# A change to a kernel

A Trainium2 kernel in raw Bass. Each change is traced through the code before it is run; then its result is given, and at the end why.

## The inputs

From the reference program:

~~~python
kernel_name = 'mk_adaln_d1_jaxref_r8_85358e'
_drawn_inputs = setup_inputs
def setup_inputs(seed: int=0):
    np.random.seed(seed)
    _w = jnp.asarray
    def _L0_attn_setup():
        import jax, jax.numpy as jnp
        import numpy as np
        B, T, D = (4, 256, 128)
        key = jax.random.key(seed)
        kx, kq, kk, kv = jax.random.split(key, 4)
        scale = 1.0 / np.sqrt(D)
        return {'x': jax.random.normal(kx, (B, T, D), dtype=jnp.float32), 'Wq': jax.random.normal(kq, (D, D), dtype=jnp.float32) * scale, 'Wk': jax.random.normal(kk, (D, D), dtype=jnp.float32) * scale, 'Wv': jax.random.normal(kv, (D, D), dtype=jnp.float32) * scale}
    _L0_attn_in = _L0_attn_setup()
    def _L0_ffn_setup():
        import jax, jax.numpy as jnp
        import numpy as np
        D = 128
        H = 256
        E = 8
        TOP_K = 2
        N_SHARED = 1
        B, S = (2, 128)
        key = jax.random.key(seed)
        ks = jax.random.split(key, 12)
        sc = 0.02
        return {'hidden': jax.random.normal(ks[0], (B, S, D), jnp.float32), 'router_w': jax.random.normal(ks[1], (D, E), jnp.float32) * sc, 'router_b': jnp.zeros((E,), jnp.float32), 'sw1': jax.random.normal(ks[2], (D, H), jnp.float32) * sc, 'sb1': jnp.zeros((H,), jnp.float32), 'sw2': jax.random.normal(ks[3], (H, D), jnp.float32) * sc, 'sb2': jnp.zeros((D,), jnp.float32), 'rw1': jax.random.normal(ks[4], (E, D, H), jnp.float32) * sc, 'rb1': jnp.zeros((E, H), jnp.float32), 'rw2': jax.random.normal(ks[5], (E, H, D), jnp.float32) * sc, 'rb2': jnp.zeros((E, D), jnp.float32)}
    _L0_ffn_in = _L0_ffn_setup()
    _L0_c = _w((lambda *s: np.random.randn(*s).astype(np.float32) * 0.05)(4, 128))
    _L0_wmod = _w((lambda *s: np.random.randn(*s).astype(np.float32) * 0.05)(128, 6 * 128) * 128 ** (-0.5))
    _d = {'L0_attn_x': _L0_attn_in['x'], 'L0_attn_Wq': _L0_attn_in['Wq'], 'L0_attn_Wk': _L0_attn_in['Wk'], 'L0_attn_Wv': _L0_attn_in['Wv'], 'L0_ffn_router_w': _L0_ffn_in['router_w'], 'L0_ffn_router_b': _L0_ffn_in['router_b'], 'L0_ffn_sw1': _L0_ffn_in['sw1'], 'L0_ffn_sb1': _L0_ffn_in['sb1'], 'L0_ffn_sw2': _L0_ffn_in['sw2'], 'L0_ffn_sb2': _L0_ffn_in['sb2'], 'L0_ffn_rw1': _L0_ffn_in['rw1'], 'L0_ffn_rb1': _L0_ffn_in['rb1'], 'L0_ffn_rw2': _L0_ffn_in['rw2'], 'L0_ffn_rb2': _L0_ffn_in['rb2'], 'L0_c': _L0_c, 'L0_wmod': _L0_wmod}
    _x0 = _d['L0_attn_x']
    _d['L0_attn_x'] = jax.random.normal(jax.random.fold_in(jax.random.key(seed), 1), (4, 512, 128), dtype=_x0.dtype)
    del _x0
    return _d
def setup_inputs(seed=0):
    import zlib
    import numpy as np
    out = dict(_drawn_inputs(seed))
    spreads = {'L0_ffn_router_b': (0.0, 0.8),
     'L0_ffn_sb1': (0.0, 0.8),
     'L0_ffn_sb2': (0.0, 0.287),
     'L0_ffn_rb1': (0.0, 0.8),
     'L0_ffn_rb2': (0.0, 0.8)}
    factors = {'L0_ffn_router_w': 8.0,
     'L0_ffn_sw1': 6.067,
     'L0_ffn_sw2': 5.556,
     'L0_ffn_rw1': 8.0,
     'L0_ffn_rw2': 8.0}
    for name, (base, spread) in spreads.items():
        noise = np.random.default_rng([zlib.crc32(name.encode()), seed]).standard_normal(out[name].shape)
        drawn = base * np.exp(spread * noise) if base else spread * noise
        out[name] = jnp.asarray(drawn.astype(out[name].dtype))
    for name, factor in factors.items():
        out[name] = (out[name] * factor).astype(out[name].dtype)
    return out
~~~

## The kernel

This version passes the check below. Parts that the changes do not touch are left out, as marked.

~~~python
import concourse.bass as bass
from concourse import mybir
from contextlib import ExitStack
import math
F32 = mybir.dt.float32
F32R = mybir.dt.float32r
ALU = mybir.AluOpType
ACT = mybir.ActivationFunctionType
AX = mybir.AxisListType
P = 128
EPS = 1e-5
def adaln_attention_moe(nc, x, early, late, router_b, w1, w2, rb2, out):
    B, S, D = x.shape
    T = S // P
    E = rb2.shape[0]
    NE = E + 1
    HC = w1.shape[2] // P
    NK = NE * HC
    assert D == P and S == 512 and w1.shape[1] == NE
    SCALE = float(D) ** -0.5
    HB = 2
    HT = T // HB
    U = B * HB
    KW = 64 + E
    WHOLE = 96
    H2_LATE = ((B - 2, 1), (B - 1, 5))
    LOGITS_LATE = ((B - 2, 4), (B - 1, 8))
    AHEAD = 4
    ROUTE_STEPS = 18
    ROUTE_ATTENTION = (7, 6)
    ROUTE_AT = (3, 0)
    WT_AT = (12, 12)
    with ExitStack() as ctx:
        def sb(name, shape, dt=F32):
            return ctx.enter_context(nc.sbuf_tensor(name, shape, dt))
        def sem(name):
            return ctx.enter_context(nc.semaphore(name))
        def full(t):
            return t.bitcast(F32)
        early_sb = sb("early_sb", [P, early.shape[1]])
# ... lines 41 to 55 left out
        order = sb("order", [P, E])
# ... lines 57 to 69 left out
        SA, CA, SB, CB, GA, GB = range(6)
        IN_WMOD = (0, 1, 3, 4, 2, 5)
# ... lines 72 to 89 left out
        x1_sb = sb("x1_sb", [P, B, T, D])
        stats = sb("stats", [P, 2, B, T, 6])
        mv = sb("mv", [P, 2, B, T, 2])
        ve = sb("ve", [P, 2, B, T])
        rstd = sb("rstd", [P, 2, B, T])
# ... lines 95 to 103 left out
        n_mid = sb("n_mid", [P, T, D])
        p_sb = sb("p_sb", [P, T, S])
        pt_sb = sb("pt_sb", [P, HB, T, HT * P])
        ct = sb("ct", [P, HT * P])
        n2_sb = sb("n2_sb", [P, T, D])
        lg = sb("lg", [P, B, T, E])
        lmax = sb("lmax", [P, B, T])
        le = sb("le", [P, B, T, E])
        ex = sb("ex", [P, B, T, E])
        es = sb("es", [P, T])
        er = sb("er", [P, T])
        pr = sb("pr", [P, T, E])
        pr_left = sb("pr_left", [P, T, E])
        top = sb("top", [P, T])
        is_top = sb("is_top", [P, T, E])
        first_of = sb("first_of", [P, T])
        chosen = sb("chosen", [P, 2, T, E])
        wt = sb("wt", [P, T, E])
        wst = sb("wst", [P, T, WHOLE + E])
        wt_t = sb("wt_t", [KW, 2, S], F32R)
        wt_rows = sb("wt_rows", [WHOLE + E, 2, S])
        wb_even = sb("wb_even", [P, E, S])
        wb = (wb_even, w_sb[:, 0:E * S].rearrange("p (e s) -> p e s", e=E))
        wt_dram = nc.dram_tensor("wt_dram", [B, E, S], F32).ap()
        h2 = sb("h2", [P, 2, S])
        h2_hi = sb("h2_hi", [P, B, S], F32R)
        h2_lo = sb("h2_lo", [P, B, S], F32R)
        SL = 4
# ... lines 132 to 137 left out
        bank = [ctx.enter_context(nc.psum_tensor(f"bank{i}", [P, 512], F32)) for i in range(8)]
        s_ps, t_ps = bank[0:2], bank[2:4]
        a_ps, q_ps, c_ps, o_ps = bank[4:8]
        hid_ps = bank[0:AHEAD]
        acc_ps = bank[6:8]
        y_last_ps = (a_ps, q_ps)
        early_in = sem("early_in")
        x_in = [sem(f"x_in{b}") for b in range(B)]
        late_in = sem("late_in")
        small_in = sem("small_in")
        w1_in = sem("w1_in")
        w2_in = sem("w2_in")
        stored = [sem(f"stored{i}") for i in range(2)]
# ... lines 151 to 196 left out
        var_eps2_ready = sem("var_eps2_ready")
        rstd2_ready = sem("rstd2_ready")
        n2_ready = sem("n2_ready")
        n2_transposed = sem("n2_transposed")
        h2_ready = sem("h2_ready")
        h2_hi_ready = sem("h2_hi_ready")
        h2_lo_ready = sem("h2_lo_ready")
# ... lines 204 to 209 left out
        wst_ready = sem("wst_ready")
        wst_transposed = sem("wst_transposed")
        wt_rows_ready = sem("wt_rows_ready")
        wt_t_ready = sem("wt_t_ready")
# ... lines 214 to 223 left out
        out_ready = sem("out_ready")
        block = ctx.enter_context(nc.Block())
        def q_pieces(b):
            return ((q_ps[:, 0:P], slice(0, P)), (c_ps[:, P:S], slice(P, S))) if b == 0 else ((q_ps[:], slice(0, S)),)
        def q_count(b, n):
            return b + 1 + (n if b == 0 else 1)
        def weighed(K):
            b, k = divmod(K, NK)
            return b * (NK - HC) + max(0, k + 1 - HC)
        @block.sync
        def _(sp):
            def load_x(b):
                sp.dma_start(x_sb[:, b], x[b].rearrange("(p t) d -> p t d", t=T)).then_inc(x_in[b], 16)
            load_x(0)
            sp.dma_start(early_sb[:], early).then_inc(early_in, 16)
            sp.dma_start(late_sb[:], late).then_inc(late_in, 16)
            for b in range(1, B):
                load_x(b)
            sp.dma_start(w1_sb, w1).then_inc(w1_in, 16)
            sp.dma_start(w2_sb, w2).then_inc(w2_in, 16)
            sp.wait_ge(consts_ready, 6)
            for q in (0, 32, 64):
                sp.dma_start(rb2_sb[q:q + E, :], rb2).then_inc(small_in, 16)
            sp.dma_start(rb_sb[:], router_b.to_broadcast([P, E])).then_inc(small_in, 16)
            def spread_weights(b):
                sp.wait_ge(wt_rows_ready, b + 1)
                sp.dma_start(wt_dram[b], wt_rows[WHOLE:WHOLE + E, b % 2]).then_inc(wt_stored, 16)
                sp.wait_ge(wt_stored, 16 * (b + 1))
                if b == 1:
                    sp.wait_ge(w_lo_ready, NE)
                for e in range(1, NE):
                    if b:
                        sp.wait_ge(wb_in[e], 16 * b)
                    if b >= 2:
                        sp.wait_ge(weighed_ready, (b - 1) * (NK - HC) - (NE - 1 - e) * HC)
                    sp.dma_start(wb[b % 2][:, e - 1], wt_dram[b, e - 1:e].to_broadcast([P, S])).then_inc(wb_in[e], 16)
            def store(b):
                sp.wait_ge(out_ready, b + 1)
                sp.dma_start(out[b].rearrange("(p t) d -> p t d", t=T), out_sb[:, b % 2]).then_inc(stored[b % 2], 16)
            def store_half(h):
                ts = slice(h * HT, (h + 1) * HT)
                sp.wait_ge(out_ready, B + h)
                sp.dma_start(out[B - 1].rearrange("(p t) d -> p t d", t=T)[:, ts], out_sb[:, (B - 1) % 2, ts]).then_inc(stored_last, 16)
            for b in range(B):
                spread_weights(b)
                if b:
                    store(b - 1)
            for h in range(HB):
                store_half(h)
            for i in range(2):
                sp.wait_ge(stored[i], 16 * ((B - i) // 2))
            sp.wait_ge(stored_last, 16 * HB)
        @block.gpsimd
        def _(pool):
# ... lines 278 to 288 left out
            def rsqrt_var(n, b, ves, rss):
                pool.wait_ge(ves, b + 1)
                pool.tensor_tensor(rstd[:, n, b], ve[:, n, b], half[:], ALU.pow).then_inc(rss, 1)
                pool.wait_ge(rss, b + 1)
            def norm1(b):
                rsqrt_var(0, b, var_eps1_ready, rstd1_ready)
                if b < 2:
                    return
                normalise(0, b, x_sb, (), 0, n_sb[:, b], n_ready)
            def normalise(n, b, src, readers, read, dst, done):
                pool.tensor_tensor(n_mid[:], src[:, b], mv[:, n, b, :, 0:1].to_broadcast([P, T, D]), ALU.subtract).then_inc(centred, 1)
                pool.wait_ge(centred, b - 1 if n == 0 else b + B - 1)
                for reader in readers:
                    pool.wait_ge(reader, read)
                pool.tensor_tensor(dst, n_mid[:], rstd[:, n, b, :, None].to_broadcast([P, T, D]), ALU.mult).then_inc(done, 1)
            def norm2(b):
                rsqrt_var(1, b, var_eps2_ready, rstd2_ready)
                normalise(1, b, x1_sb, (n2_transposed,), b, n2_sb[:], n2_ready)
            def add_vrow(b):
                pool.wait_ge(vrow_ready, 1)
                pool.wait_ge(n_ready, b + 1)
                pool.tensor_tensor(x_sb[:, b], x_sb[:, b], vrow[:, b:b + 1].to_broadcast([P, T, D]), ALU.add).then_inc(vrow_added, 1)
            def router_exp(b):
                pool.wait_ge(logits_less_max_ready, b + 1)
                pool.tensor_tensor(ex[:, b], euler[:], le[:, b], ALU.pow).then_inc(router_exp_ready, 1)
            def h2_split_lo(b):
                pool.wait_ge(h2_hi_ready, b + 1)
                pool.tensor_tensor(h2_lo[:, b], h2[:, b % 2], full(h2_hi[:, b]), ALU.subtract).then_inc(h2_lo_ready, 1)
            def weights_lo(e):
                pool.wait_ge(w_hi_ready, e + 1)
                pool.tensor_tensor(w1_lo[:, e], w1_sb[:, e], full(w1_hi[:, e]), ALU.subtract)
                pool.tensor_tensor(w2_lo[:, e], w2_sb[:, e], full(w2_hi[:, e]), ALU.subtract).then_inc(w_lo_ready, 1)
# ... lines 321 to 324 left out
            pool.tensor_tensor(wv_ga[:], wv[:, None].to_broadcast([P, B, D]), ga[:, :, None].to_broadcast([P, B, D]),
                               ALU.mult).then_inc(wv_ga_ready, 1)
            for u in range(U):
                b, first = u // HB, u % HB == 0
# ... lines 329 to 337 left out
                if u == 1:
                    pool.wait_ge(wvt_ga_ready, 1)
                    pool.wait_ge(cols1_ready, 1)
                    pool.tensor_tensor(wvg[:], wvt_ga[:], ca1[:, :, None].to_broadcast([P, B, D]), ALU.mult).then_inc(wvg_ready, 1)
                if u == U - 3:
                    norm2(0)
                if u >= 3:
                    for e in range(NE * (u - 3) // (U - 3), NE * (u - 2) // (U - 3)):
                        weights_lo(e)
            h2_split_lo(1)
            norm2(B - 2)
            norm2(B - 1)
            for b in range(2, B):
                h2_split_lo(b)
                router_exp(b)
        @block.scalar
        def _(act):
            act.wait_ge(early_in, 16)
            act.activation(silu_e[:], c_t, ACT.Exp, scale=-1.0).then_inc(silu_exp_ready, 1)
            def ht_make(b):
                act.wait_ge(n_transposed, b + 1)
                if b == 0:
                    act.wait_ge(cols1_ready, 1)
                else:
                    act.wait_ge(ht_lo_ready, b)
                    act.wait_ge(ht_hi_ready, b)
                act.activation(ht, a_ps[:], ACT.Identity, scale=ca1[:, b:b + 1], bias=cols[:, SA, b:b + 1]).then_inc(ht_ready, 1)
                act.wait_ge(ht_ready, b + 1)
                if b >= 2:
                    act.wait_ge(scores_ready, T * (b - 1))
                    act.wait_ge(ht_lo_ready, b - 1)
                act.activation(ht_hi[:, b % 2], ht, ACT.Copy).then_inc(ht_hi_ready, 1)
            def q_split_hi(b):
                if b >= 2:
                    act.wait_ge(scores_ready, T * (b - 1))
                    act.wait_ge(q_lo_ready, b)
                for n, (ps, cs) in enumerate(q_pieces(b)):
                    act.wait_ge(q_ready, q_count(b, n))
                    act.activation(q_hi[:, b % 2, cs], ps, ACT.Copy).then_inc(q_hi_ready, 1)
            def exps(n):
                b, t = divmod(n, T)
                act.wait_ge(row_max_ready, n + 1)
                if b:
                    act.wait_ge(p_transposed, n - T + 1)
                act.activation(p_sb[:, t], s_ps[n % 2][:], ACT.Exp, bias=nmax[:, b, t:t + 1],
                               accum_out=rsum[:, b, t:t + 1]).then_inc(probs_ready, 1)
            def pt_evict(n):
                u, i = divmod(n, HT)
                act.wait_ge(p_transposed, n + 1)
                if u >= 2:
                    act.wait_ge(context_ready, u - 1)
                act.activation(pt_sb[:, u % 2, :, i * P:(i + 1) * P], t_ps[n % 2][:].rearrange("p (k q) -> p k q", k=T),
                               ACT.Copy).then_inc(pt_ready, 1)
            def c_evict(u):
                act.wait_ge(context_ready, u + 1)
                if u:
                    act.wait_ge(attention_ready, u)
                act.activation(ct[:], c_ps[:, 0:HT * P], ACT.Copy).then_inc(ct_ready, 1)
            def h2_make(b):
                act.wait_ge(n2_transposed, b + 1)
                act.wait_ge(cols1_ready, 2)
                if b >= 2:
                    act.wait_ge(h2_lo_ready, b - 1)
                    act.wait_ge(router_mm, b - 1)
                act.activation(h2[:, b % 2], a_ps[:], ACT.Identity, scale=cb1[:, b:b + 1], bias=cols[:, SB, b:b + 1]).then_inc(h2_ready, 1)
                act.wait_ge(h2_ready, b + 1)
                act.activation(h2_hi[:, b], h2[:, b % 2], ACT.Copy).then_inc(h2_hi_ready, 1)
            def weights_hi(e):
                if e == 0:
                    act.wait_ge(w1_in, 16)
                    act.wait_ge(w2_in, 16)
                act.activation(w1_hi[:, e], w1_sb[:, e], ACT.Copy)
                act.activation(w2_hi[:, e], w2_sb[:, e], ACT.Copy).then_inc(w_hi_ready, 1)
            def router_exp(b):
                act.wait_ge(logits_less_max_ready, b + 1)
                act.activation(ex[:, b], le[:, b], ACT.Exp).then_inc(router_exp_ready, 1)
            ht_make(0)
            q_split_hi(0)
            ht_make(1)
            for u in range(U + 1):
                b, first = u // HB, u % HB == 0
                for i in range(HT):
                    if i == 0 and first and 0 < b < B - 1:
                        ht_make(b + 1)
                    if u:
                        pt_evict(HT * (u - 1) + i)
                    if i == 1 and u == U - 1:
                        h2_make(1)
                    if i == 0 and not first and b + 1 < B:
                        q_split_hi(b + 1)
                    if u < U:
                        exps(HT * u + i)
                    if i == 0 and u == U - 2:
                        router_exp(0)
                if u == U - 3:
                    h2_make(0)
                if u >= 2:
                    c_evict(u - 2)
                if u == 0:
                    act.wait_ge(wv_ga_transposed, 1)
                    act.activation(wvt_ga[:], o_ps[:].rearrange("p (b d) -> p b d", b=B), ACT.Copy).then_inc(wvt_ga_ready, 1)
                if u == 1:
                    act.wait_ge(vrow_mm, 1)
                    act.activation(vrow[:], c_ps[:].rearrange("p (b d) -> p b d", b=B), ACT.Copy).then_inc(vrow_ready, 1)
                if 2 <= u < U:
                    for e in range(NE * (u - 2) // (U - 2), NE * (u - 1) // (U - 2)):
                        weights_hi(e)
            def gelus(K):
                b, k = divmod(K, NK)
                act.wait_ge(hidden_ready, K + 1)
                if K >= SL:
                    if (K - SL) % NK < HC:
                        act.wait_ge(t_hi_ready, K - SL + 1)
                        act.wait_ge(t_lo_ready, K - SL + 1)
                    else:
                        act.wait_ge(weighed_ready, weighed(K - SL))
                act.activation(act_sb[:, K % SL], hid_ps[K % AHEAD][:], ACT.Gelu, bias=b1[:, k // HC, k % HC:k % HC + 1]).then_inc(gelu_ready, 1)
            def split_hi(K):
# ... lines 456 to 464 left out
                act.activation(t_hi[:, K % SL], src[:, K % SL], ACT.Copy).then_inc(t_hi_ready, 1)
            def weight_rows(b):
                act.wait_ge(wst_transposed, b + 1)
                if b >= 2:
                    act.wait_ge(wt_stored, 16 * (b - 1))
                act.activation(wt_rows[WHOLE:, b % 2], a_ps[WHOLE:WHOLE + E, :], ACT.Copy).then_inc(wt_rows_ready, 1)
            def y_evac(b, cs=slice(0, S)):
                act.wait_ge(accumulated, (b + 1) * NK)
                if b >= 2:
                    act.wait_ge(y_transposed, b - 1)
                act.activation(y_sb[:, b % 2, cs], acc_ps[b % 2][:, cs], ACT.Identity, scale=gb[:, b:b + 1],
                               bias=gbb2[:, b:b + 1]).then_inc(y_ready, 1)
            router_exp(1)
            weight_rows(0)
            gelus(0)
            gelus(1)
            c_evict(U - 1)
            for K in range(B * NK):
                b, k = divmod(K, NK)
                if 2 <= K + 1 < B * NK:
# ... lines 485 to 496 left out
        def _(dve):
            def layer_stats(n, b, src, sts, t0, t1):
                for t in range(t0, t1):
                    i = dve.bn_stats(stats[:, n, b, t], src[:, b, t])
                i.then_inc(sts, 1)
            def layer_mean_var(n, b, sts, mvs, ves):
                dve.wait_ge(sts, (b + 1) * (1 if n == 0 else HB))
                for t in range(T):
                    i = dve.bn_aggr(mv[:, n, b, t], stats[:, n, b, t])
                i.then_inc(mvs, 1)
                dve.wait_ge(mvs, b + 1)
                dve.tensor_scalar(ve[:, n, b], mv[:, n, b, :, 1], EPS, None, ALU.add).then_inc(ves, 1)
            def stats1(b):
                dve.wait_ge(x_in[b], 16)
                layer_stats(0, b, x_sb, stats1_ready, 0, T)
                layer_mean_var(0, b, stats1_ready, mean_var1_ready, var_eps1_ready)
            def norm1(b, t0, t1):
                dve.wait_ge(rstd1_ready, b + 1)
                for t in range(t0, t1):
                    i = dve.tensor_scalar(n_sb[:, b, t], x_sb[:, b, t], mv[:, 0, b, t, 0:1], rstd[:, 0, b, t:t + 1],
                                          ALU.subtract, ALU.mult)
                if t1 == T:
                    i.then_inc(n_ready, 1)
            def ht_split_lo(b):
                dve.wait_ge(ht_hi_ready, b + 1)
                if b >= 2:
                    dve.wait_ge(scores_ready, T * (b - 1))
                dve.tensor_tensor(ht_lo[:, b % 2], ht, full(ht_hi[:, b % 2]), ALU.subtract).then_inc(ht_lo_ready, 1)
            def q_split_lo(b, n=0):
                ps, cs = q_pieces(b)[n]
                dve.wait_ge(q_hi_ready, q_count(b, n))
                if b >= 2:
                    dve.wait_ge(scores_ready, T * (b - 1))
                dve.tensor_tensor(q_lo[:, b % 2, cs], ps, full(q_hi[:, b % 2, cs]), ALU.subtract).then_inc(q_lo_ready, 1)
            def row_max(n):
                dve.wait_ge(scores_ready, n + 1)
                dve.tensor_reduce(nmax[:, n // T, n % T:n % T + 1], s_ps[n % 2][:], AX.X, ALU.max, negate=True).then_inc(row_max_ready, 1)
            def row_sums(u):
                b, t0 = u // HB, HT * (u % HB)
                dve.wait_ge(probs_ready, HT * (u + 1))
                dve.reciprocal(rinv[:, b, t0:t0 + HT], rsum[:, b, t0:t0 + HT]).then_inc(rinv_ready, 1)
            def residual(u):
                b, t0 = u // HB, HT * (u % HB)
                dve.wait_ge(rinv_ready, u + 1)
                dve.wait_ge(attention_ready, u + 1)
                dve.wait_ge(vrow_added, b + 1)
                for t in range(t0, t0 + HT):
                    i = dve.scalar_tensor_tensor(x1_sb[:, b, t], o_ps[:, (t - t0) * D:(t - t0 + 1) * D], rinv[:, b, t:t + 1],
                                                 x_sb[:, b, t], ALU.mult, ALU.add)
                i.then_inc(x1_ready, 1)
            def stats2(u):
                b, t0 = u // HB, HT * (u % HB)
                dve.wait_ge(x1_ready, u + 1)
                layer_stats(1, b, x1_sb, stats2_ready, t0, t0 + HT)
                if u % HB == HB - 1:
                    layer_mean_var(1, b, stats2_ready, mean_var2_ready, var_eps2_ready)
            def router_logits(b):
                dve.wait_ge(router_mm, b + 1)
                if b == 0:
                    dve.wait_ge(small_in, 64)
                dve.tensor_tensor(lg[:, b], q_ps[:, b * T * E:(b + 1) * T * E].rearrange("p (t e) -> p t e", t=T),
                                  rb_sb[:, None, :].to_broadcast([P, T, E]), ALU.add).then_inc(logits_ready, 1)
                dve.wait_ge(logits_ready, b + 1)
                dve.tensor_reduce(lmax[:, b], lg[:, b], AX.X, ALU.max).then_inc(logit_max_ready, 1)
                dve.wait_ge(logit_max_ready, b + 1)
                dve.tensor_tensor(le[:, b], lg[:, b], lmax[:, b, :, None].to_broadcast([P, T, E]), ALU.subtract).then_inc(logits_less_max_ready, 1)
            def router_steps(b):
                count = [ROUTE_STEPS * b]
                def step(make, *args):
                    if count[0]:
                        dve.wait_ge(route_steps_done, count[0])
                    make(*args).then_inc(route_steps_done, 1)
                    count[0] += 1
                def by_token(a):
                    return a[:, :, None].to_broadcast([P, T, E])
                dve.wait_ge(router_exp_ready, b + 1)
                step(dve.tensor_reduce, es[:], ex[:, b], AX.X, ALU.add)
                yield
                step(dve.reciprocal, er[:], es[:])
                yield
                step(dve.tensor_tensor, pr[:], ex[:, b], by_token(er), ALU.mult)
                yield
                for n, left in enumerate((pr, pr_left)):
                    step(dve.tensor_reduce, top[:], left[:], AX.X, ALU.max)
                    yield
                    step(dve.tensor_tensor, is_top[:], left[:], by_token(top), ALU.is_ge)
                    yield
                    step(dve.tensor_tensor, is_top[:], is_top[:], order[:, None].to_broadcast([P, T, E]), ALU.mult)
                    yield
                    step(dve.tensor_reduce, first_of[:], is_top[:], AX.X, ALU.max)
                    yield
                    step(dve.tensor_tensor, chosen[:, n], is_top[:], by_token(first_of), ALU.is_equal)
                    yield
                    if n == 0:
                        step(dve.scalar_tensor_tensor, pr_left[:], chosen[:, 0], -2.0, pr[:], ALU.mult, ALU.add)
                        yield
                step(dve.tensor_tensor, chosen[:, 0], chosen[:, 0], chosen[:, 1], ALU.add)
                yield
                step(dve.tensor_tensor, wt[:], chosen[:, 0], pr[:], ALU.mult)
                yield
                if b:
                    dve.wait_ge(wst_transposed, b)
                step(dve.tensor_copy, wst[:, :, 0:E].bitcast(F32R), wt[:])
                yield
                dve.tensor_copy(wst[:, :, 64:64 + E].bitcast(F32R), wt[:])
                step(dve.tensor_copy, wst[:, :, WHOLE:WHOLE + E], wt[:])
                assert count[0] == ROUTE_STEPS * (b + 1)
                dve.tensor_tensor(wst[:, :, 32:32 + E].bitcast(F32R), wt[:], wst[:, :, 0:E], ALU.subtract).then_inc(wst_ready, 1)
                yield
            def weights_t(b):
                dve.wait_ge(wt_rows_ready, b + 1)
                if b >= 2:
                    dve.wait_ge(accumulated, (b - 1) * NK)
                dve.tensor_copy(wt_t[:, b % 2], a_ps[0:KW, :]).then_inc(wt_t_ready, 1)
            stats1(0)
            dve.wait_ge(silu_exp_ready, 1)
            dve.tensor_scalar(silu_d[:], silu_e[:], 1.0, None, ALU.add).then_inc(silu_steps, 1)
            dve.wait_ge(silu_steps, 1)
            dve.reciprocal(silu_r[:], silu_d[:]).then_inc(silu_steps, 1)
            dve.wait_ge(silu_steps, 2)
            dve.tensor_tensor(silu_s[:], silu_r[:], c_t, ALU.mult).then_inc(silu_steps, 1)
            norm1(0, 0, T)
            dve.wait_ge(modulation_mm, 1)
            dve.tensor_copy(cols[:, SA:CA + 1], t_ps[0][:, 0:2 * B].rearrange("p (m b) -> p m b", m=2)).then_inc(cols_ready, 1)
            dve.wait_ge(cols_ready, 1)
            dve.tensor_scalar(ca1[:], cols[:, CA], 1.0, None, ALU.add).then_inc(cols1_ready, 1)
            stats1(1)
            dve.wait_ge(g_ready, 1)
            dve.tensor_scalar(g_f[:], q_ps[:, 0:D], SCALE, None, ALU.mult).then_inc(g_split_steps, 1)
            dve.wait_ge(g_split_steps, 1)
            dve.tensor_copy(g_hi[:], g_f[:]).then_inc(g_split_steps, 1)
# ... lines 628 to 653 left out
            def set_up(u):
                if u == 0:
                    ht_split_lo(1)
                if u == 3:
                    dve.wait_ge(small_in, 64)
                    dve.tensor_copy(rb2_hi[:], rb2_sb[:]).then_inc(rb2_steps, 1)
                    dve.wait_ge(rb2_steps, 1)
                    dve.tensor_copy(rb2_st[0:64], full(rb2_hi[0:64]))
                    dve.tensor_tensor(rb2_st[64:KW], rb2_sb[64:KW], full(rb2_hi[64:KW]), ALU.subtract).then_inc(rb2_steps, 1)
            route = router_steps(0)
            def route_on(n):
                for _ in range(n):
                    next(route)
            for u in range(U + 1):
# ... lines 668 to 678 left out
                    row_sums(u - 3)
                if u:
                    if not first and b + 1 < B:
                        q_split_lo(b + 1)
                    if first and b < B - 1:
                        ht_split_lo(b + 1)
                if u == U:
                    router_logits(1)
                if u >= 3:
                    residual(u - 3)
                    stats2(u - 3)
                if not first and b + 3 < B:
                    stats1(b + 3)
                if u < U:
                    set_up(u)
                if u == U - 2:
                    route_on(ROUTE_ATTENTION[0])
                if u == U - 1:
                    route_on(ROUTE_STEPS - sum(ROUTE_ATTENTION))
            row_sums(U - 2)
            row_sums(U - 1)
            residual(U - 2)
            stats2(U - 2)
            def weigh(K):
                b, k = divmod(K, NK)
                if k < HC:
                    return
                e = k // HC
                dve.wait_ge(gelu_ready, K + 1)
                dve.wait_ge(wb_in[e], 16 * (b + 1))
                if K >= SL:
                    dve.wait_ge(t_hi_ready, K - SL + 1)
                    dve.wait_ge(t_lo_ready, K - SL + 1)
                elif K == HC:
                    dve.wait_ge(context_ready, U)
                dve.tensor_tensor(t_sb[:, K % SL], act_sb[:, K % SL], wb[b % 2][:, e - 1], ALU.mult).then_inc(weighed_ready, 1)
            def split_lo(K):
                k = K % NK
                dve.wait_ge(t_hi_ready, K + 1)
                if K >= SL:
                    dve.wait_ge(accumulated, K - SL + 1)
                src = act_sb if k < HC else t_sb
                dve.tensor_tensor(t_lo[:, K % SL], src[:, K % SL], full(t_hi[:, K % SL]), ALU.subtract).then_inc(t_lo_ready, 1)
            def output(b):
                dve.wait_ge(y_transposed, b + 1)
                if b >= 2:
                    dve.wait_ge(stored[b % 2], 16 * (b // 2))
                dve.tensor_tensor(out_sb[:, b % 2].rearrange("p t d -> p (t d)"), a_ps[:],
                                  x1_sb[:, b].rearrange("p t d -> p (t d)"), ALU.add).then_inc(out_ready, 1)
            def output_half(h):
                ts = slice(h * HT, (h + 1) * HT)
                dve.wait_ge(y_transposed, B + h)
                if h == 0 and B > 2:
                    dve.wait_ge(stored[(B - 1) % 2], 16 * ((B - 1) // 2))
                dve.tensor_tensor(out_sb[:, (B - 1) % 2, ts], y_last_ps[h][:, 0:HT * P].rearrange("p (t d) -> p t d", t=HT),
                                  x1_sb[:, B - 1, ts], ALU.add).then_inc(out_ready, 1)
            weights_t(0)
            split_lo(0)
            residual(U - 1)
            stats2(U - 1)
            for K in range(B * NK):
                b, k = divmod(K, NK)
                if K + 1 < B * NK:
                    weigh(K + 1)
                if b + 1 < B:
                    if k == ROUTE_AT[b > 0]:
                        route = router_steps(b + 1)
                    if k >= ROUTE_AT[b > 0]:
                        next(route, None)
                if K:
                    split_lo(K)
                for late, when in LOGITS_LATE:
                    if K == when + 1:
                        router_logits(late)
                if b + 1 < B:
                    if k >= ROUTE_AT[b > 0] and (b == 0 or k < 5):
                        next(route, None)
                    if k == WT_AT[b > 0] + 3:
                        weights_t(b + 1)
                if b and k == 6:
                    output(b - 1)
            for h in range(HB):
                output_half(h)
        @block.tensor
        def _(pe):
            def product(ps, lhs, rhs, start=True, stop=True):
                pe.matmul(ps, lhs[0], rhs[0], start=start, stop=False)
                pe.matmul(ps, lhs[0], rhs[1], start=False, stop=False)
                return pe.matmul(ps, lhs[1], rhs[0], start=False, stop=stop)
            def n_transposes(b):
                pe.wait_ge(n_ready, b + 1)
                if b == 0:
                    pe.wait_ge(consts_ready, 7)
                else:
                    pe.wait_ge(ht_ready, b)
                for t in range(T):
                    i = pe.transpose(a_ps[:, t * P:(t + 1) * P], n_sb[:, b, t], ident[:])
                i.then_inc(n_transposed, 1)
            def q_project(b):
                pe.wait_ge(ht_hi_ready, b + 1)
                pe.wait_ge(ht_lo_ready, b + 1)
                if b == 0:
                    pe.wait_ge(g_split_steps, 3)
                else:
                    pe.wait_ge(q_lo_ready, b + 1)
                for ps, cs in q_pieces(b):
                    i = product(ps, (g_hi[:], g_lo[:]), (ht_hi[:, b % 2, cs], ht_lo[:, b % 2, cs])).then_inc(q_ready, 1)
            def scores(n):
                b, t = divmod(n, T)
                if t == 0 or n == 1:
                    pe.wait_ge(q_hi_ready, b + 1 + (n > 0))
                    pe.wait_ge(q_lo_ready, b + 1 + (n > 0))
                if n >= 2:
                    pe.wait_ge(probs_ready, n - 1)
                cs = slice(t * P, (t + 1) * P)
                product(s_ps[n % 2][:], (q_hi[:, b % 2, cs], q_lo[:, b % 2, cs]), (ht_hi[:, b % 2], ht_lo[:, b % 2])).then_inc(scores_ready, 1)
# ... lines 795 to 803 left out
            def context(u):
                b = u // HB
                pe.wait_ge(n_ready, b + 1)
                pe.wait_ge(pt_ready, HT * (u + 1))
                if u:
                    pe.wait_ge(ct_ready, u)
                else:
                    pe.wait_ge(vrow_ready, 1)
                for k in range(T):
                    i = pe.matmul(c_ps[:, 0:HT * P], n_sb[:, b, k], pt_sb[:, u % 2, k], start=(k == 0), stop=(k == T - 1))
                i.then_inc(context_ready, 1)
            def project_out(u):
                b = u // HB
                pe.wait_ge(ct_ready, u + 1)
                if u == 0:
                    pe.wait_ge(wvg_ready, 1)
                else:
                    pe.wait_ge(x1_ready, u)
                for t in range(HT):
                    i = pe.matmul(o_ps[:, t * D:(t + 1) * D], ct[:, t * P:(t + 1) * P], wvg[:, b], start=True, stop=True)
                i.then_inc(attention_ready, 1)
            def n2_transposes(b):
                pe.wait_ge(n2_ready, b + 1)
                pe.wait_ge(ht_ready, B)
                if b:
                    pe.wait_ge(h2_ready, b)
                if b >= 2:
                    pe.wait_ge(wt_t_ready, 1)
                for t in range(T):
                    i = pe.transpose(a_ps[:, t * P:(t + 1) * P], n2_sb[:, t], ident[:])
                i.then_inc(n2_transposed, 1)
            def router(b):
                pe.wait_ge(h2_ready, b + 1)
                if b == 0:
                    pe.wait_ge(q_lo_ready, B + 1)
                for t in range(T):
                    i = pe.matmul(q_ps[:, (b * T + t) * E:(b * T + t + 1) * E], h2[:, b % 2, t * P:(t + 1) * P], router_w, start=True, stop=True)
                i.then_inc(router_mm, 1)
            def w_transposes(b):
                pe.wait_ge(wst_ready, b + 1)
                pe.wait_ge(h2_ready, B - 2 if b == 0 else B)
                if b:
                    pe.wait_ge(wt_t_ready, b)
                if b >= 2:
                    pe.wait_ge(out_ready, b - 1)
                for t in range(T):
                    i = pe.transpose(a_ps[0:WHOLE + E, t * P:(t + 1) * P], wst[:, t], ident[:])
                i.then_inc(wst_transposed, 1)
            def modulation(ps, parts):
                for n, m in enumerate(parts):
                    i = pe.matmul(ps[:, n * B:(n + 1) * B], wmod[:, IN_WMOD[m]], silu_s[:], start=True, stop=True)
                i.then_inc(modulation_mm, 1)
# ... lines 856 to 858 left out
            pe.wait_ge(late_in, 16)
            pe.matmul(q_ps[:, 0:D], wq, wk, start=True, stop=True).then_inc(g_ready, 1)
            modulation(t_ps[1], (SB, CB, GA, GB))
            q_project(0)
            n_transposes(1)
            for u in range(U + 1):
# ... lines 865 to 870 left out
                    if u:
                        p_transposes(HT * (u - 1) + i)
                    if i == 0 and not first and b + 1 < B:
                        q_project(b + 1)
                    if i == 0 and u == U - 2:
                        router(0)
                if u == U:
                    router(1)
                if u == 0:
                    pe.wait_ge(wv_ga_ready, 1)
                    for n in range(B):
                        i = pe.transpose(o_ps[:, n * D:(n + 1) * D], wv_ga[:, n], ident[:])
                    i.then_inc(wv_ga_transposed, 1)
                if u == 1:
                    pe.wait_ge(wvt_ga_ready, 1)
                    pe.wait_ge(sa_c_ready, 1)
                    for n in range(B):
                        i = pe.matmul(c_ps[:, n * D:(n + 1) * D], sa_c[:, n], wvt_ga[:, n], start=True, stop=True)
                    i.then_inc(vrow_mm, 1)
                if u >= 3:
                    project_out(u - 3)
                if u in (U - 3, U - 1):
                    n2_transposes((u - U + 3) // HB)
                if u >= 2:
                    context(u - 2)
            def hidden(K):
                b, k = divmod(K, NK)
                e, c = divmod(k, HC)
                if k == 0:
                    pe.wait_ge(h2_hi_ready, b + 1)
                    pe.wait_ge(h2_lo_ready, b + 1)
                if b == 0 and c == 0:
                    pe.wait_ge(w_lo_ready, e + 1)
                if K < 2:
                    pe.wait_ge(probs_ready, T * B - 1 + K)
                elif K < AHEAD:
                    pe.wait_ge(pt_ready, T * B - 3 + K)
                else:
                    pe.wait_ge(gelu_ready, K - AHEAD + 1)
                cs = slice(c * P, (c + 1) * P)
                product(hid_ps[K % AHEAD][:], (w1_hi[:, e, cs], w1_lo[:, e, cs]), (h2_hi[:, b], h2_lo[:, b])).then_inc(hidden_ready, 1)
            def accumulate(K):
                b, k = divmod(K, NK)
# ... lines 914 to 926 left out
            def expert_bias(b):
                pe.wait_ge(wt_t_ready, b + 1)
                if b == 0:
                    pe.wait_ge(rb2_steps, 2)
                pe.matmul(acc_ps[b % 2][:], rb2_st[:], wt_t[:, b % 2], start=False, stop=False)
            def y_transposes(b):
                pe.wait_ge(y_ready, b + 1)
                pe.wait_ge(wt_t_ready, min(b + 2, B))
                if b:
                    pe.wait_ge(out_ready, b)
                for t in range(T):
                    i = pe.transpose(a_ps[:, t * P:(t + 1) * P], y_sb[:, b % 2, t * P:(t + 1) * P], ident[:])
                i.then_inc(y_transposed, 1)
            def y_transposes_half(h):
                pe.wait_ge(y_ready, B + h)
                pe.wait_ge(out_ready, B - 1)
                pe.wait_ge(logits_ready, B)
                for t in range(HT):
                    n = h * HT + t
                    i = pe.transpose(y_last_ps[h][:, t * P:(t + 1) * P], y_sb[:, (B - 1) % 2, n * P:(n + 1) * P], ident[:])
                i.then_inc(y_transposed, 1)
            w_transposes(0)
            hidden(0)
            hidden(1)
            project_out(U - 2)
            context(U - 1)
            hidden(2)
            hidden(3)
            project_out(U - 1)
# ... lines 956 to 975 left out
def kernel(L0_attn_x, L0_attn_Wq, L0_attn_Wk, L0_attn_Wv, L0_ffn_router_w, L0_ffn_router_b, L0_ffn_sw1, L0_ffn_sb1,
# ... lines 977 to 981 left out
    E, D, H = f(L0_ffn_rw1).shape
# ... lines 983 to 987 left out
    late = np.concatenate([f(L0_attn_Wq), f(L0_attn_Wk), f(L0_attn_Wv), f(L0_ffn_router_w),
                           b1.reshape(P, -1), f(L0_ffn_sb2)[:, None]], axis=1)
# ... lines 990 to 995 left out
    args = [nc.dram_tensor(n, a.shape, mybir.dt.from_np(a.dtype), kind="ExternalInput").ap() for n, a in arrays.items()]
    out = nc.dram_tensor("out", arrays["x"].shape, F32, kind="ExternalOutput").ap()
# ... lines 998 to 1001 left out
~~~

## The check

Each version is built for the chip and then run in the instruction-level simulator with its race detector on. The run must end, and the outputs must be finite and agree with the reference within bounds. A version can fail by a data race, a semaphore race, a deadlock, NaN or inf, wrong values, a read of memory that it has not written, or a refusal by the build. The simulator fills memory that was never written with NaN and refuses most reads of bytes that still belong to an earlier tile.

## Change 1, to the kernel above

~~~diff
--- before.py
+++ after.py
@@ -23,12 +23,15 @@
     U = B * HB
     KW = 64 + E
     WHOLE = 96
-    H2_LATE = ((B - 2, 1), (B - 1, 5))
-    LOGITS_LATE = ((B - 2, 4), (B - 1, 8))
+    H2_LATE = ((B - 2, 1), (B - 1, 29))
+    LOGITS_LATE = ((B - 2, 14), (B - 1, 33))
+    NORM2_LAST = 24
+    H2_LO_LATE = ((B - 2, 19), (B - 1, 35))
     AHEAD = 4
     ROUTE_STEPS = 18
     ROUTE_ATTENTION = (7, 6)
-    ROUTE_AT = (3, 0)
+    ROUTE_PASSAGE = 6
+    ROUTE_AT = 3
     WT_AT = (12, 12)
     with ExitStack() as ctx:
         def sb(name, shape, dt=F32):
@@ -107,18 +110,12 @@
         ct = sb("ct", [P, HT * P])
         n2_sb = sb("n2_sb", [P, T, D])
         lg = sb("lg", [P, B, T, E])
-        lmax = sb("lmax", [P, B, T])
         le = sb("le", [P, B, T, E])
         ex = sb("ex", [P, B, T, E])
-        es = sb("es", [P, T])
-        er = sb("er", [P, T])
-        pr = sb("pr", [P, T, E])
-        pr_left = sb("pr_left", [P, T, E])
-        top = sb("top", [P, T])
-        is_top = sb("is_top", [P, T, E])
-        first_of = sb("first_of", [P, T])
-        chosen = sb("chosen", [P, 2, T, E])
-        wt = sb("wt", [P, T, E])
+        es = sb("es", [P, T])[:]
+        top = sb("top", [P, T])[:]
+        first_of = sb("first_of", [P, T])[:]
+        chosen_first = sb("chosen_first", [P, T, E])[:]
         wst = sb("wst", [P, T, WHOLE + E])
         wt_t = sb("wt_t", [KW, 2, S], F32R)
         wt_rows = sb("wt_rows", [WHOLE + E, 2, S])
@@ -141,6 +138,17 @@
         hid_ps = bank[0:AHEAD]
         acc_ps = bank[6:8]
         y_last_ps = (a_ps, q_ps)
+        def in_q_bank(n, width, count):
+            o = (B + n) * T * E
+            t = q_ps[:, o:o + count * width]
+            return t.rearrange("p (n w) -> p n w", n=count)
+        pr = in_q_bank(0, E, T)
+        pr_left = in_q_bank(1, E, T)
+        is_top = in_q_bank(2, E, T)
+        chosen = (chosen_first, in_q_bank(3, E, T))
+        wt = in_q_bank(4, E, T)
+        er = in_q_bank(5, T, 1)[:, 0]
+        lmax = in_q_bank(6, T, B)
         early_in = sem("early_in")
         x_in = [sem(f"x_in{b}") for b in range(B)]
         late_in = sem("late_in")
@@ -345,10 +353,9 @@
                     for e in range(NE * (u - 3) // (U - 3), NE * (u - 2) // (U - 3)):
                         weights_lo(e)
             h2_split_lo(1)
-            norm2(B - 2)
-            norm2(B - 1)
             for b in range(2, B):
-                h2_split_lo(b)
+                rsqrt_var(1, b, var_eps2_ready, rstd2_ready)
+            for b in range(2, B):
                 router_exp(b)
         @block.scalar
         def _(act):
@@ -421,18 +428,16 @@
                         ht_make(b + 1)
                     if u:
                         pt_evict(HT * (u - 1) + i)
-                    if i == 1 and u == U - 1:
-                        h2_make(1)
                     if i == 0 and not first and b + 1 < B:
                         q_split_hi(b + 1)
                     if u < U:
                         exps(HT * u + i)
                     if i == 0 and u == U - 2:
                         router_exp(0)
-                if u == U - 3:
-                    h2_make(0)
                 if u >= 2:
                     c_evict(u - 2)
+                if u in (U - 3, U - 1):
+                    h2_make((u - U + 3) // HB)
                 if u == 0:
                     act.wait_ge(wv_ga_transposed, 1)
                     act.activation(wvt_ga[:], o_ps[:].rearrange("p (b d) -> p b d", b=B), ACT.Copy).then_inc(wvt_ga_ready, 1)
@@ -474,8 +479,8 @@
                     act.wait_ge(y_transposed, b - 1)
                 act.activation(y_sb[:, b % 2, cs], acc_ps[b % 2][:, cs], ACT.Identity, scale=gb[:, b:b + 1],
                                bias=gbb2[:, b:b + 1]).then_inc(y_ready, 1)
+            weight_rows(0)
             router_exp(1)
-            weight_rows(0)
             gelus(0)
             gelus(1)
             c_evict(U - 1)
@@ -550,6 +555,16 @@
                 layer_stats(1, b, x1_sb, stats2_ready, t0, t0 + HT)
                 if u % HB == HB - 1:
                     layer_mean_var(1, b, stats2_ready, mean_var2_ready, var_eps2_ready)
+            def norm2(b, t):
+                if t == 0:
+                    dve.wait_ge(rstd2_ready, b + 1)
+                    dve.wait_ge(n2_transposed, b)
+                i = dve.tensor_scalar(n2_sb[:, t], x1_sb[:, b, t], mv[:, 1, b, t, 0:1], rstd[:, 1, b, t:t + 1], ALU.subtract, ALU.mult)
+                if t == T - 1:
+                    i.then_inc(n2_ready, 1)
+            def h2_split_lo(b):
+                dve.wait_ge(h2_hi_ready, b + 1)
+                dve.tensor_tensor(h2_lo[:, b], h2[:, b % 2], full(h2_hi[:, b]), ALU.subtract).then_inc(h2_lo_ready, 1)
             def router_logits(b):
                 dve.wait_ge(router_mm, b + 1)
                 if b == 0:
@@ -570,38 +585,38 @@
                 def by_token(a):
                     return a[:, :, None].to_broadcast([P, T, E])
                 dve.wait_ge(router_exp_ready, b + 1)
-                step(dve.tensor_reduce, es[:], ex[:, b], AX.X, ALU.add)
+                step(dve.tensor_reduce, es, ex[:, b], AX.X, ALU.add)
                 yield
-                step(dve.reciprocal, er[:], es[:])
+                step(dve.reciprocal, er, es)
                 yield
-                step(dve.tensor_tensor, pr[:], ex[:, b], by_token(er), ALU.mult)
+                step(dve.tensor_tensor, pr, ex[:, b], by_token(er), ALU.mult)
                 yield
                 for n, left in enumerate((pr, pr_left)):
-                    step(dve.tensor_reduce, top[:], left[:], AX.X, ALU.max)
+                    step(dve.tensor_reduce, top, left, AX.X, ALU.max)
                     yield
-                    step(dve.tensor_tensor, is_top[:], left[:], by_token(top), ALU.is_ge)
+                    step(dve.tensor_tensor, is_top, left, by_token(top), ALU.is_ge)
                     yield
-                    step(dve.tensor_tensor, is_top[:], is_top[:], order[:, None].to_broadcast([P, T, E]), ALU.mult)
+                    step(dve.tensor_tensor, is_top, is_top, order[:, None].to_broadcast([P, T, E]), ALU.mult)
                     yield
-                    step(dve.tensor_reduce, first_of[:], is_top[:], AX.X, ALU.max)
+                    step(dve.tensor_reduce, first_of, is_top, AX.X, ALU.max)
                     yield
-                    step(dve.tensor_tensor, chosen[:, n], is_top[:], by_token(first_of), ALU.is_equal)
+                    step(dve.tensor_tensor, chosen[n], is_top, by_token(first_of), ALU.is_equal)
                     yield
                     if n == 0:
-                        step(dve.scalar_tensor_tensor, pr_left[:], chosen[:, 0], -2.0, pr[:], ALU.mult, ALU.add)
+                        step(dve.scalar_tensor_tensor, pr_left, chosen[0], -2.0, pr, ALU.mult, ALU.add)
                         yield
-                step(dve.tensor_tensor, chosen[:, 0], chosen[:, 0], chosen[:, 1], ALU.add)
+                step(dve.tensor_tensor, chosen[0], chosen[0], chosen[1], ALU.add)
                 yield
-                step(dve.tensor_tensor, wt[:], chosen[:, 0], pr[:], ALU.mult)
+                step(dve.tensor_tensor, wt, chosen[0], pr, ALU.mult)
                 yield
                 if b:
                     dve.wait_ge(wst_transposed, b)
-                step(dve.tensor_copy, wst[:, :, 0:E].bitcast(F32R), wt[:])
+                step(dve.tensor_copy, wst[:, :, 0:E].bitcast(F32R), wt)
                 yield
-                dve.tensor_copy(wst[:, :, 64:64 + E].bitcast(F32R), wt[:])
-                step(dve.tensor_copy, wst[:, :, WHOLE:WHOLE + E], wt[:])
+                dve.tensor_copy(wst[:, :, 64:64 + E].bitcast(F32R), wt)
+                step(dve.tensor_copy, wst[:, :, WHOLE:WHOLE + E], wt)
                 assert count[0] == ROUTE_STEPS * (b + 1)
-                dve.tensor_tensor(wst[:, :, 32:32 + E].bitcast(F32R), wt[:], wst[:, :, 0:E], ALU.subtract).then_inc(wst_ready, 1)
+                dve.tensor_tensor(wst[:, :, 32:32 + E].bitcast(F32R), wt, wst[:, :, 0:E], ALU.subtract).then_inc(wst_ready, 1)
                 yield
             def weights_t(b):
                 dve.wait_ge(wt_rows_ready, b + 1)
@@ -682,8 +697,6 @@
                         q_split_lo(b + 1)
                     if first and b < B - 1:
                         ht_split_lo(b + 1)
-                if u == U:
-                    router_logits(1)
                 if u >= 3:
                     residual(u - 3)
                     stats2(u - 3)
@@ -695,6 +708,11 @@
                     route_on(ROUTE_ATTENTION[0])
                 if u == U - 1:
                     route_on(ROUTE_STEPS - sum(ROUTE_ATTENTION))
+            router_logits(1)
+            route = router_steps(1)
+            route_on(ROUTE_PASSAGE)
+            for t in range(T):
+                norm2(2, t)
             row_sums(U - 2)
             row_sums(U - 1)
             residual(U - 2)
@@ -741,9 +759,9 @@
                 if K + 1 < B * NK:
                     weigh(K + 1)
                 if b + 1 < B:
-                    if k == ROUTE_AT[b > 0]:
+                    if b and k == ROUTE_AT:
                         route = router_steps(b + 1)
-                    if k >= ROUTE_AT[b > 0]:
+                    if b == 0 or k >= ROUTE_AT:
                         next(route, None)
                 if K:
                     split_lo(K)
@@ -751,10 +769,15 @@
                     if K == when + 1:
                         router_logits(late)
                 if b + 1 < B:
-                    if k >= ROUTE_AT[b > 0] and (b == 0 or k < 5):
+                    if b and k >= ROUTE_AT:
                         next(route, None)
                     if k == WT_AT[b > 0] + 3:
                         weights_t(b + 1)
+                if NORM2_LAST <= K < NORM2_LAST + T:
+                    norm2(B - 1, K - NORM2_LAST)
+                for late, when in H2_LO_LATE:
+                    if K == when:
+                        h2_split_lo(late)
                 if b and k == 6:
                     output(b - 1)
             for h in range(HB):
@@ -836,6 +859,8 @@
                 pe.wait_ge(h2_ready, b + 1)
                 if b == 0:
                     pe.wait_ge(q_lo_ready, B + 1)
+                else:
+                    pe.wait_ge(wst_ready, b)
                 for t in range(T):
                     i = pe.matmul(q_ps[:, (b * T + t) * E:(b * T + t + 1) * E], h2[:, b % 2, t * P:(t + 1) * P], router_w, start=True, stop=True)
                 i.then_inc(router_mm, 1)
@@ -874,8 +899,6 @@
                         q_project(b + 1)
                     if i == 0 and u == U - 2:
                         router(0)
-                if u == U:
-                    router(1)
                 if u == 0:
                     pe.wait_ge(wv_ga_ready, 1)
                     for n in range(B):
@@ -889,10 +912,10 @@
                     i.then_inc(vrow_mm, 1)
                 if u >= 3:
                     project_out(u - 3)
+                if u >= 2:
+                    context(u - 2)
                 if u in (U - 3, U - 1):
                     n2_transposes((u - U + 3) // HB)
-                if u >= 2:
-                    context(u - 2)
             def hidden(K):
                 b, k = divmod(K, NK)
                 e, c = divmod(k, HC)
@@ -946,6 +969,7 @@
                     i = pe.transpose(y_last_ps[h][:, t * P:(t + 1) * P], y_sb[:, (B - 1) % 2, n * P:(n + 1) * P], ident[:])
                 i.then_inc(y_transposed, 1)
             w_transposes(0)
+            router(1)
             hidden(0)
             hidden(1)
             project_out(U - 2)
~~~

### Trace

1. The diff, hunk by hunk.
   - Constants: `H2_LATE` becomes ((2,1),(3,29)) and `LOGITS_LATE` ((2,14),(3,33)). `NORM2_LAST`=24, `H2_LO_LATE`=((2,19),(3,35)) and `ROUTE_PASSAGE`=6 are new, and `ROUTE_AT` is 3. `WT_AT` stays (12,12).
   - Buffers: `lmax`, `er`, `pr`, `pr_left`, `is_top`, `chosen[1]` and `wt` move from SBUF into `q_ps` (bank 5).
   - Pool: loses `norm2(2)`, `norm2(3)`, `h2_split_lo(2)` and `h2_split_lo(3)`; keeps the two `rsqrt_var` calls.
   - Scalar: `h2_make(0)` and `h2_make(1)` go after `c_evict`; `weight_rows(0)` goes before `router_exp(1)`.
   - Vector: gains `norm2(b, t)` and `h2_split_lo`; router operands are renamed; `router_logits(1)`, six routing steps and `norm2(2, t)` follow the attention loop. In the expert loop, the routing pace changes, and `norm2(3, ·)` at K=24..27 and `h2_split_lo` at K=19 and 35 are added.
   - Tensor: `router(b)` for b>0 waits on `wst_ready`; `router(1)` moves after `w_transposes(0)`; `context` goes before `n2_transposes`.

2. Layout in bank 5. B=4, T=4, E=8, so the logits take columns 0..127. `in_q_bank(n)` starts at (4+n)*32: pr 128, pr_left 160, is_top 192, chosen[1] 224, wt 256, er 288..291, lmax 320..335. All lie below 512 and are disjoint. The views are [P,4,8], `er` is [P,4], and `lmax[:, b]` is [P,4].

3. Operand legality. The Trainium skill's PSUM page says that a VectorE instruction may take only one tensor input from PSUM, the second being read as zeros. Does any step take two?
   - `pr` = ex (SBUF) * er (PSUM). `is_top` = left (PSUM) against top (SBUF), then times `order` (SBUF).
   - `chosen[n]` = is_top (PSUM) against first_of (SBUF). `pr_left` uses chosen_first (SBUF) and pr (PSUM).
   - `chosen[0]` = SBUF plus PSUM. `wt` = SBUF times PSUM. The last subtract takes wt (PSUM) and wst (SBUF). `le` = lg (SBUF) minus lmax (PSUM).
   
   None takes two, and the PSUM writes are fp32, a 4-byte dtype as that page requires.

4. Bank 5 between TensorE and VectorE. Could `router(b)` write while routing of b-1 uses the bank? `pe.wait_ge(wst_ready, b)` comes after the last subtract of routing b-1, and the following `router_logits(b)` waits on `router_mm`. For b=0, `q_lo_ready` 5 covers the two pieces of batch 0 and one each of batches 1 to 3. The matmuls' `start=True` clears bits rather than data, so values written by VectorE survive. This conflict closes.

5. The passage after attention. `router_logits(1)` waits for `router(1)`, which waits for `wst_ready` 1. The printed `route_on` calls give 7 and 18-13=5 steps; the remaining 6 match `ROUTE_ATTENTION[1]`, whose use is on omitted lines. Then `router_exp(1)` on Scalar follows `weight_rows(0)`, which needs only `wst_transposed` 1; TensorE issues that transpose just before `router(1)`. `norm2(2, 0)` waits for `rstd2_ready` 3, fed by `stats2(5)` already done at u=8, and for `n2_transposed` 2 from u=7. No cycle there.

6. Moved attention calls. At u=7, TensorE runs `project_out(4)`, `context(5)`, `n2_transposes(1)`; Scalar runs `c_evict(5)`, then `h2_make(1)`. `context(5)` needs `ct_ready` 5 from `c_evict(4)` at u=6 and `pt_ready` 12, reached by the evictions of u=6. These waits point backwards only.

7. Routing 1 pace. Six steps in the passage, then one `next` per K for b=0 (the second is under `if b and ...`): K=0..11 gives 12, total 18. So `wst_ready` reaches 2 at K=11, in time for the transposes of `WT_AT`=12.

8. What does `w_transposes(1)` wait for? Its unchanged lines are
   `pe.wait_ge(wst_ready, b + 1)`
   `pe.wait_ge(h2_ready, B - 2 if b == 0 else B)`.
   For b=1 this asks for `h2_ready` >= 4. Each `h2_make` increments it once, so 4 needs `h2_make(3)`. Before the change `H2_LATE` put batch 3 at 5 and Pool ran `norm2(3)` early, so the count could arrive before 12. Now the number is 29. Does a wait elsewhere let it still arrive?

9. Follow the inputs of `h2_ready` 4.
   - `h2_make(3)` has `act.wait_ge(n2_transposed, b + 1)`, that is 4.
   - `n2_transposes(3)` has `pe.wait_ge(n2_ready, b + 1)`, that is 4.
   - `n2_ready` is now incremented by Pool for batches 0 and 1, and by Vector's `norm2(2, T-1)` and `norm2(3, T-1)`. The fourth comes from `if NORM2_LAST <= K < NORM2_LAST + T`, with t=3 at K=27.

   So `w_transposes(1)` cannot run until Vector passes K=27.

10. Can Vector reach K=27? At b=0, `if k == WT_AT[b > 0] + 3: weights_t(b + 1)` fires at K=15. `weights_t(1)` has `dve.wait_ge(wt_rows_ready, b + 1)`, that is 2. The second increment comes from Scalar's `weight_rows(1)`, which has `act.wait_ge(wst_transposed, b + 1)`, that is 2. That comes from `w_transposes(1)`, which needs `h2_ready` 4.

11. The circle: Vector at K=15 waits for `weight_rows(1)`, which waits for `w_transposes(1)`, which waits for `h2_make(3)`, then `n2_transposes(3)`, then `norm2(3, 3)` on Vector at K=27, behind the K=15 wait on the same in-order queue. Each printed link is a semaphore wait or Vector's program order. The call sites of the late `h2_make`, `n2_transposes` and `w_transposes` are on omitted lines, but the circle holds wherever they stand, since the waits are inside the functions and both Vector calls are printed. Even if the queue stops sooner (`router_logits(2)` also sits at K=15), the result is the same.

12. Could an extra `h2_ready` or `wt_rows_ready` increment break it? The helpers increment once per batch, and nothing printed adds another. The late `H2_LATE` number agrees with norm2 at 24..27, so `h2_make(3)` is meant to come late; the `B` in `w_transposes` was right only when both late batches preceded the transposes of batch 1.

13. Remaining places, briefly. `h2_split_lo(2)` at K=19 and `(3)` at K=35 each precede their batch's first hidden product, at K=36 and K=54. `y_transposes_half(1)` into bank 5 comes after the last accumulations, which need routing 3's weights. The omitted parts of `accumulate` and `split_hi` do not enter the circle.

14. Weighing. Bank sharing, PSUM operands and the moved attention calls close. The circle of steps 9 to 11 is certain on every schedule and is met in batch 0 of the experts, before any output is stored. The run is expected to hang.

Verdict before the run: it deadlocks (chance of passing: 3 in 100).

### Result

The version deadlocked.

~~~text
DeadlockException: Deadlock detected!
simulate(): machine quiescent with 8 timeline(s) still parked — deadlock:
  Core 0: ACT waits for PE, PE waits for ACT.
  Core 0: ACT is stuck at I-575 (Activation, kernel.py:475): wst_transposed (Sem171) is 1 and must be >= 2. PE I-2531 (Matmult, kernel.py:875) would add 1, but comes 4 instructions after I-2527, where PE is stuck; 2 more instructions would add to it.
  Core 0: PE is stuck at I-2527 (EventSemaphore, just before kernel.py:875): h2_ready (Sem161) is 3 and must be >= 4. ACT I-699 (Activation, kernel.py:409) would add 1, but comes 70 instructions after I-575, where ACT is stuck.
  Core 0: SP is stuck at I-77 (DMACopy, kernel.py:258): wt_rows_ready (Sem172) is 1 and must be >= 2. ACT I-575 (Activation, kernel.py:475) would add 1, but ACT is stuck at it; 2 more instructions would add to it.
  Core 0: DVE is stuck at I-1473 (EventSemaphore, just before kernel.py:732): gelu_ready (Sem175) is 16 and must be >= 17. ACT I-578 (Activation, kernel.py:459) would add 1, but comes 2 instructions after I-575, where ACT is stuck; 55 more instructions would add to it.
  Core 0: PL is stuck at I-270 (TensorTensor, kernel.py:321): logits_less_max_ready (Sem169) is 2 and must be >= 3. DVE I-1484 (TensorTensor, kernel.py:577) would add 1, but comes 7 instructions after I-1473, where DVE is stuck; 1 more instruction would add to it.
~~~

## Trying a fix

Steps 8 to 11 found this fault: PE's `h2_ready` at 3, needing 4, is `w_transposes(1)`, and ACT's `wst_transposed` at 1, needing 2, is `weight_rows(1)`. The wait must cover only `h2_make` calls already issued: 2, 3, 4, 4 for the four batches.

~~~diff
--- before.py
+++ after.py
@@ -867,5 +867,5 @@
             def w_transposes(b):
                 pe.wait_ge(wst_ready, b + 1)
-                pe.wait_ge(h2_ready, B - 2 if b == 0 else B)
+                pe.wait_ge(h2_ready, min(b + 2, B))
                 if b:
                     pe.wait_ge(wt_t_ready, b)
~~~

Batch 1's transpose then needs only `h2_make(2)`, already done, so the circle opens. Batch 2 still needs 4, with likely call sites 29 then 30. Reuse of `a_ps` by `n2_transposes(3)` is guarded by `n2_ready` 4, which follows `weights_t(1)` and `output(0)` on Vector. The main risks are left-out call sites and a second fault in the later schedule that this deadlock hid. Chance of passing: 83 in 100.

The patched version passed the check.

The run confirms that asking for 3 in batch 1 clears the deadlock and that the rest of the schedule passes; nothing was run on a chip. The patch cures the fault and gives up no part of the change. The call sites 29 and 30 were inferred from the numbers in `H2_LATE` and `WT_AT`; the calls themselves stand on left-out lines. `pe.wait_ge(wt_t_ready, 1)` in `n2_transposes` does not cover `output(0)`'s read of `a_ps` for batch 3, which leans on `n2_ready` 4; a wait for `out_ready` 1 would state it.

## Why change 1 failed

The rule, from the code and the message: a wait for a count may ask only for increments that can arrive without the work it releases. `B` asked batch 1 for all four `h2_make` calls. Before the change `(B - 1, 5)` stood against `WT_AT` 12, with `norm2(B - 1)` early on Pool, which likely protected it. A chip would hang too (not run): the Trainium skill's page on hangs names unsatisfiable semaphore waits as a cause.

The trace in hindsight. The verdict before the run was right. Step 8 decided it by quoting the `B` wait and counting four `h2_make` calls. The circle of steps 9 to 11, through Vector's `weights_t(1)` and `norm2(3, 3)`, also holds in the code, but the run met a shorter one between Scalar and TensorE: `weight_rows(1)` stands ahead of `h2_make(3)` on Scalar's queue. Vector stopped earlier in the same trip K=15, at `weigh(16)`; step 11 allowed for an earlier stop. Step 7's time for the transposes rested on left-out call sites. The failing run ended before `router_logits(2)`, so it tested the bank 5 sharing of step 4 only through batch 1's routing; the patched version keeps that sharing and passed with all four batches.

To carry over. When a producer is moved later in an engine's queue, recheck every cumulative wait that counts it, and see whether a consumer of that wait's result stands, on any queue, ahead of the producer or of something that the producer waits for.
